# A change to a kernel

A Trainium2 kernel in raw Bass. Each change is traced through the code before it is run; then its result is given, and at the end why.

## The inputs

From the reference program:

~~~python
kernel_name = 'mk_adaln_d2_jaxref_r8_0219d5'
~~~

The reference program's inputs, by name, type and shape:

~~~text
L0_attn_x: float32 [8, 512, 128]
L0_attn_norm1_g: float32 [128]
L0_attn_norm1_b: float32 [128]
L0_attn_qkv_w: float32 [384, 128]
L0_attn_proj_w: float32 [128, 128]
L0_attn_proj_b: float32 [128]
L0_attn_norm2_g: float32 [128]
L0_attn_norm2_b: float32 [128]
L0_attn_fc1_w: float32 [512, 128]
L0_attn_fc1_b: float32 [512]
L0_attn_fc2_w: float32 [128, 512]
L0_attn_fc2_b: float32 [128]
L0_ffn_Wg: float32 [8, 128, 512]
L0_ffn_Wu: float32 [8, 128, 512]
L0_ffn_Wd: float32 [8, 512, 128]
L0_c: float32 [8, 128]
L0_wmod: float32 [128, 768]
L1_attn_Wqkv: float32 [128, 384]
L1_attn_Wout: float32 [128, 128]
L1_attn_head_scales: float32 [8]
L1_attn_head_dirs: float32 [8, 3]
L1_ffn_Wq: float32 [16, 64, 128]
L1_ffn_Wk: float32 [16, 64, 128]
L1_ffn_Wv: float32 [8, 64, 128]
L1_ffn_Ws: float32 [16, 8, 128]
L1_ffn_Wd: float32 [16, 8, 128]
L1_ffn_Wo: float32 [8, 128, 64]
L1_c: float32 [8, 128]
L1_wmod: float32 [128, 768]
~~~

## The kernel

This version passes the check below. Parts that the changes do not touch are left out, as marked.

~~~python
from contextlib import ExitStack
import concourse.bass as bass
from concourse import mybir
F32 = mybir.dt.float32
F32R = mybir.dt.float32r
BF16 = mybir.dt.bfloat16
ALU = mybir.AluOpType
ACT = mybir.ActivationFunctionType
X_AXIS = mybir.AxisListType.X
P = 128
NB = 8
T = 512
NT = T // P
H0, D0 = 16, 8
NJ = 4
NE = 8
H1, D1 = 8, 16
HS, DS = 16, 64
NP = HS // 2
VW = DS + 1
# ... lines 21 to 30 stand in the diff
BIG = 3.0e38
MASKED = -1.0e30
SA0, CA0, GA0, SB0, CB0, GB0, SA1, CA1, GA1, SB1, CB1, GB1 = range(12)
LNS = 6
N1, N2 = NT * H1, NT * HS
A1 = 7
E1 = A1 + N1 + 3
MARKS = {"load": 1, "attn0": 24, "moe_in": 3, "experts": NE * NJ, "attn1": E1 + 6, "gates": 13,
# ... lines 39 to 45 stand in the diff
    return n - by_vector(n, by_v)
def by_vector(n, by_v):
    return sum(m < n for m in by_v)
def head_steps():
    steps = [("queries", 0), ("queries", 1)]
    for m in range(N2):
# ... lines 52 to 83 stand in the diff
def weight(name, m):
    return HEAD1_SHARE if name == "attn1" and A1 < m <= E1 else FINISH_SHARE if name == "finish" else 1
def mark_of(k):
    return k + 1 if k < BEGIN else k + 1 - BEGIN if k < FINISH_AT else (k - FINISH_AT) // 2 + 1 if k < CLOSE_AT else k + 1 - CLOSE_AT
def step_of(k):
    return (*HEAD_STEPS[k], TURN[k]) if 0 <= k < len(HEAD_STEPS) else ("rest", 0, 0)
def build(nc, a, row_table, out):
    ctx = ExitStack()
    with ctx:
        def sb(name, shape, dt=F32):
            return ctx.enter_context(nc.sbuf_tensor(name, shape, dt))
        def sem(name, per=0):
            s = ctx.enter_context(nc.semaphore(name))
            return s, per
# ... lines 98 to 102 left out
        head_of16 = sb("head_of16", [P, H1])
# ... lines 104 to 114 left out
        Wd = sb("Wd", [P, 2, NJ, P])
        W1 = sb("W1", [P, 3 * P])
        Wout = sb("Wout", [P, P])
        WqT = sb("WqT", [P, HS * DS])
# ... lines 119 to 125 stand in the diff
        rows1b = sb("rows1b", [P, P])
        HQ = HS // NQ
        xin = sb("xin", [P, NT, P])
# ... lines 129 to 183 left out
        eq = part(1024, [2 * NT * HS, NE])
        cand = part(2048, [2 * NT * HS, NE])
        oh1 = part(3072, [2 * NT * HS, NE])
        oh2 = part(4096, [2 * NT * HS, NE])
        top = sb("top", [P, 2, 2 * NT * HS])
        pick = sb("pick", [P, 2 * NT * HS])
        sigd = sb("sigd", [P, 2, NT * HS])
# ... lines 191 to 197 stand in the diff
        keys = sb("keys", [P, HS, T], F32R)
        q_high = sb("q_high", [P, 3, HS // 2, P], F32R)
        q_low = sb("q_low", [P, 3, HS // 2, P], F32R)
# ... lines 201 to 214 stand in the diff
            return t[:, :].rearrange("p (i c) -> p i c", i=NT)
        def wait(eng, s, b, k):
            number, offset = b
            k += offset * s[1]
            if not (isinstance(number, int) and number * s[1] + k <= 0):
                eng.wait_ge(s[0], number * s[1] + k)
# ... lines 221 to 229 left out
        rows1b_in = sem("rows1b_in", 16)
        table_out = sem("table_out")
        experts_in = [sem("experts_even", 48 * NE // 2), sem("experts_odd", 48 * NE // 2)]
# ... lines 233 to 258 left out
        fc1_ps = sem("fc1_ps", NJ)
        hid_r = sem("hid_r", NJ)
# ... lines 261 to 266 left out
        gu_g = sem("gu_g", NE * NJ)
        gu_u = sem("gu_u", NE * NJ)
        silu_r = sem("silu_r", NE * NJ)
        act_r = sem("act_r", NE * NJ)
        down_ps = sem("down_ps", NE * NJ)
# ... lines 272 to 300 left out
        masko_r = sem("masko_r", 1)
        pv_ps = sem("pv_ps", NT)
        pv_r = sem("pv_r", NT)
        vprod_r = sem("vprod_r", by_pool(NQ * NT, VALUES_V))
        vprod_v = sem("vprod_v", len(VALUES_V))
        vals_r = sem("vals_r", NQ * NT)
        k_ps = sem("k_ps", NP)
        kh_r = sem("kh_r", HS)
        ks_r = sem("ks_r", NP)
# ... lines 310 to 330 stand in the diff
        raw_qkv = part(0, [3, P])
        raw_proj = part(384, [P])
        raw_fc1 = part(512, [4, P])
# ... lines 334 to 337 left out
        raw_wo = part(4096, [4, P])
# ... lines 339 to 360 left out
        turns = ([(raw_qkv[:, i, :], qkvT[:, i * P:(i + 1) * P]) for i in range(3)]
                 + [(raw_proj, projT[:, :])]
                 + [(raw_fc1[:, i, :], fc1T[:, i * P:(i + 1) * P]) for i in range(4)]
                 + [(raw_fc2[:, i, :], fc2T[:, i, :]) for i in range(4)]
# ... lines 365 to 371 stand in the diff
        def schedule(stages, work):
            running = {}
            def marks_of(parts):
                return [(name, b, m) for name, b, *some in parts for m in (some[0] if some else range(1, MARKS[name] + 1))]
# ... lines 376 to 394 left out
        def program(eng, stages):
            def of(names, b, offset=0):
                return [(name, (b, offset)) for name in names]
            def after_heads(b, offset=0):
                return [("finish", (b, offset)), ("values", (b, offset + 1), range(1, CLOSE_BEHIND + 1)), ("close", (b, offset)),
                        ("values", (b, offset + 1), range(CLOSE_BEHIND + 1, BEGIN_BEHIND + 1)), ("begin", (b, offset + 1)),
                        ("values", (b, offset + 1), range(BEGIN_BEHIND + 1, MARKS["values"] + 1))]
            schedule(stages, [(of(FRONT_A, 0), []), (of(("experts",), 0), []),
                              (of(FRONT_B, 0), []), (of(FRONT_A, 1) + of(("experts",), 1), of(("values", "begin"), 0))])
            second = eng.alloc_register("second")
            with eng.Fori(1, NB - 1) as b:
                schedule(stages, [(of(("heads",), b, -1), of(FRONT_B, b) + of(FRONT_A, b, 1))])
                eng.reg_mov(second, b)
                c = eng.snap(second, min_val=1, max_val=NB - 2)
                schedule(stages, [(of(("experts",), c, 1), after_heads(c, -1))])
            last = NB - 1
            schedule(stages, [(of(("heads",), last - 1), of(FRONT_B, last)),
                              (after_heads(last, -1), []), (of(("heads", "finish", "close"), last), [])])
        def queries_of(bank_k, odd):
            return bank_k[DS * odd:DS * odd + DS, :].rearrange("p (a t) -> p a t", a=4)
        def own_half(part, j, odd):
            return part[DS * odd:DS * odd + DS, j % 3, :, :].rearrange("p (a o) t -> p a o t", o=2)[:, :, odd, :]
        def other_half(part, j, odd):
            return part[DS - DS * odd:2 * DS - DS * odd, j % 3, :, :].rearrange("p (a o) t -> p a o t", o=2)[:, :, odd, :]
        def value_piece(n):
            i, q = n // NQ, n % NQ
# ... lines 421 to 431 stand in the diff
                             (3, a["L0_attn_norm2_b"]), (8, a["L0_attn_fc2_b"])):
                sp.dma_start(col_rows[row:row + 1, :], src.rearrange("(o p) -> o p", o=1)).then_inc(small_in[0], 16)
            sp.dma_start(col_rows[4:8, :], a["L0_attn_fc1_b"].rearrange("(j p) -> j p", p=P)).then_inc(small_in[0], 16)
            for i in range(NT):
                sp.dma_start(proj_b_row[:, i, :], a["L0_attn_proj_b"].rearrange("(o p) -> o p", o=1)).then_inc(small_in[0], 16)
            sp.dma_start(crow[0], a["L0_c"]).then_inc(small_in[0], 16)
            sp.dma_start(crow[1], a["L1_c"]).then_inc(small_in[0], 16)
            sp.dma_start(scales, a["L1_attn_head_scales"].rearrange("(o h) -> o h", o=1)).then_inc(small_in[0], 16)
            sp.wait_ge(const_g[0], 3)
            sp.dma_start(dirs.rearrange("o (h d) -> o h d", h=H1)[:, :, 0:3],
                         a["L1_attn_head_dirs"].rearrange("(o h) d -> o h d", o=1)).then_inc(small_in[0], 16)
            sp.dma_start(wmod[0], a["L0_wmod"]).then_inc(small_in[0], 16)
            sp.dma_start(wmod[1], a["L1_wmod"]).then_inc(small_in[0], 16)
            sp.wait_ge(setup_done[0], 1)
            sp.dma_start(row_table, rtab.rearrange("b m c -> b (m c)")).then_inc(table_out[0], 16)
            def expert(b, e):
                wait(sp, down_ps, b, NJ * (e - 1) if e >= 2 else 0)
                sp.dma_start(Wg[:, e % 2, :], a["L0_ffn_Wg"][e, :, :]).then_inc(experts_in[e % 2][0], 16)
                sp.dma_start(Wu[:, e % 2, :], a["L0_ffn_Wu"][e, :, :]).then_inc(experts_in[e % 2][0], 16)
                sp.dma_start(Wd[:, e % 2, :, :], a["L0_ffn_Wd"][e, :, :].rearrange("(j p) c -> p j c", p=P)).then_inc(experts_in[e % 2][0], 16)
            def experts(b):
# ... lines 453 to 456 left out
            def load(b):
                wait(sp, x3_r, b, 0)
                sp.dma_start(xin[:, :, :], a["L0_attn_x"][bass.ds(b[0] + b[1], 1), :, :].rearrange("o (i p) c -> p (o i) c", p=P)).then_inc(x_in[0], 16)
                if isinstance(b[0], int) and sum(b) == 0:
                    sp.wait_ge(table_out[0], 16)
                sp.dma_start(rows0[:, :, :].rearrange("p m c -> p (m c)"), row_table[bass.ds(b[0] + b[1], 1), 0:3 * P].to_broadcast([P, 3 * P])).then_inc(x_in[0], 16)
                wait(sp, WoutG_r, b, 0)
                sp.dma_start(rows1a[:, :], row_table[bass.ds(b[0] + b[1], 1), 3 * P:4 * P].to_broadcast([P, P])).then_inc(rows1a_in[0], 16)
                expert(b, 0)
# ... lines 466 to 481 stand in the diff
            g.memset(ident[:, :], 0.0)
            g.memset(dirs, 0.0)
# ... lines 484 to 486 left out
            g.memset(head_of16[:, :], 1.0)
# ... lines 488 to 493 left out
            g.memset(nmax[:, :], 0.0).then_inc(const_g[0], 3)
# ... lines 495 to 516 left out
            def attn0(b):
# ... lines 518 to 523 left out
                g.tensor_tensor(x2g, x2[:, :, :], rows0[:, 2:3, :].to_broadcast([P, NT, P]), ALU.mult).then_inc(x2g_r[0], 1)
                wait(g, x2g_r, b, 1)
                wait(g, x_in, b, 32)
                g.tensor_tensor(xg[:, :, :], x2g, xin[:, :, :], ALU.add).then_inc(xg_r[0], 1)
# ... lines 528 to 531 left out
            def attn1(b):
# ... lines 533 to 536 left out
                for h in range(H1 // 2, H1):
                    g.tensor_tensor(k1z[:, h, :], k1T, head_of16[:, h:h + 1].to_broadcast([P, T]), ALU.mult).then_inc(k1z_r[1][0], 1)
                wait(g, rows1a_in, b, 16)
                wait(g, out1_ps, b, 0)
                g.tensor_tensor(WoutG[:, :], Wout[:, :], rows1a[:, :], ALU.mult).then_inc(WoutG_r[0], 1)
# ... lines 542 to 544 left out
            def gates(b):
                yield 2
                for r in range(2):
                    wait(g, topk_v, b, 2 + 5 * r)
                    g.tensor_tensor(cand, eq, first_wins[:, :].unsqueeze(1).to_broadcast([P, 2 * NT * HS, NE]), ALU.mult).then_inc(topk_g[0], 1)
# ... lines 550 to 558 left out
                g.tensor_tensor(w1, o1h, sig[:, 0, :].unsqueeze(2).to_broadcast([P, half, NE]), ALU.mult).then_inc(mix_g[0], 1)
                g.tensor_tensor(w2, o2h, sig[:, 1, :].unsqueeze(2).to_broadcast([P, half, NE]), ALU.mult).then_inc(mix_g[0], 1)
                wait(g, mix_g, b, 2)
                g.tensor_tensor(mixf, w1, w2, ALU.add).then_inc(mix_g[0], 1)
# ... lines 563 to 569 stand in the diff
                        if n >= NPROD:
                            wait(g, vals_r, b, n - NPROD + 1)
# ... lines 572 to 601 stand in the diff
                for i in range(src_tiles):
                    last = pe.transpose(dst[:, i * P:(i + 1) * P], src(i), ident[:, :])
                return last
# ... lines 605 to 630 left out
            def ln_turn(b, n, dst):
                wait(pe, ln_n, b, n + 1)
                transposes(dst, lambda i: nrm[:, i, :]).then_inc(ln_T[0], 1)
# ... lines 634 to 690 left out
            def experts(b):
# ... lines 692 to 782 left out
            def values(b):
                wait(pe, pT_r, b, 0)
                wait(pe, oa_r, b, 0)
                for n in range(NQ * NT):
                    if n == 0:
                        for i in range(2):
                            pe.matmul((TB, OB)[i][:, :], hdT[:, i * P:(i + 1) * P], WvT[:, :], start=True, stop=True).then_inc(pv_ps[0], 1)
                    if n % NQ == 0 and n // NQ in (1, 2):
# ... lines 791 to 796 stand in the diff
                        if p < 2:
                            wait(pe, hdB_r, b, 1)
# ... lines 799 to 801 left out
                        pe.matmul((TB, OB)[p % 2][:, :], WkT[:, p * P:(p + 1) * P], hdB[:, :], start=True, stop=True).then_inc(k_ps[0], 1)
# ... lines 803 to 806 left out
            def heads(b):
                wait(pe, ks_r, b, NP)
                yield from steps(b, BEGIN, FINISH_AT)
            def finish(b):
                yield from steps(b, FINISH_AT, CLOSE_AT)
            def close(b):
                yield from steps(b, CLOSE_AT, len(HEAD_STEPS) + 1)
            def steps(b, first, end):
                for k in range(first, end):
# ... lines 816 to 824 stand in the diff
                        last.then_inc(s_ps[0], 1)
                    if kind == "head":
# ... lines 827 to 829 left out
                        if h2 == 0:
                            wait(pe, q_both, b, j + 1)
# ... lines 832 to 847 stand in the diff
                    kind, m, turn = step_of(k - 3)
                    if kind == "head":
                        i, h = m // HS, m % HS
                        if m == 0:
                            wait(pe, vals_r, b, NQ * NT)
                        if h % GROUP == 0 and m >= GROUP:
                            wait(pe, oa_r, b, m // GROUP)
# ... lines 855 to 865 left out
        def _(s):
# ... lines 867 to 873 left out
            s.dma_start(raw_wo.rearrange("p i (a d) -> p (i a) d", a=2), a["L1_ffn_Wo"].rearrange("e f d -> f e d")).then_inc(raw_in[0], 16)
# ... lines 875 to 882 left out
            def ln_out(b, n, dst, src, scale, bias):
                wait(s, ln_T, b, n)
                s.activation(dst, src, ACT.Identity, scale=scale, bias=bias).then_inc(ln_evac[0], 1)
            def attn0(b):
# ... lines 887 to 891 left out
                for k in range(2):
                    wait(s, emin_r, b, 2 + k)
                    s.activation(kexp[:, 2 * k:2 * k + 2, :], kmin[:, 2 * k:2 * k + 2, :], ACT.Exp).then_inc(eexp_r[0], 1)
                    s.activation(v0[:, 2 * k:2 * k + 2, 0:P], (F2, F3)[k][:, :].rearrange("p (i c) -> p i c", i=2)[:, :, P:2 * P], ACT.Copy).then_inc(v0_r[0], 1)
                yield 11
                wait(s, att0_T, b, 1)
                s.activation(attT[:, :], F1[:, :], ACT.Copy).then_inc(attT0_r[0], 1)
# ... lines 899 to 911 left out
            def experts(b):
# ... lines 913 to 919 left out
            def attn1(b):
# ... lines 921 to 924 left out
                s.activation(q1T[:, :], F0[:, :], ACT.Copy).then_inc(q1_r[0], 1)
                wait(s, qkv1_ps, b, 3)
                s.activation(v1[:, :, :, 0:D1], F3[:, :].rearrange("p (i h d) -> p i h d", i=NT, h=H1), ACT.Copy).then_inc(v1_r[0], 1)
                wait(s, k1_r, b, 1)
                for h in range(H1 // 2):
                    s.activation(k1z[:, h, :], k1T, ACT.Copy, scale=head_of16[:, h:h + 1]).then_inc(k1z_r[0][0], 1)
                yield A1
                for n in range(N1 + 2):
                    if n >= 2:
# ... lines 934 to 936 left out
                        s.activation(p1T[:, m % 2, 0:w], F3[:, 0:w], ACT.Copy).then_inc(p1T_r[0], 1)
# ... lines 938 to 946 left out
                s.activation(attT[:, :], F0[:, :], ACT.Copy).then_inc(attT1_r[0], 1)
# ... lines 948 to 962 left out
            def values(b):
                wait(s, vals_r, b, 0)
                for n in range(NQ * NT):
                    if n == 0 or n % NQ == NQ // 2:
                        for i in (0, 1) if n == 0 else (n // NQ + 1,) if 1 <= n // NQ < NT - 1 else ():
                            wait(s, pv_ps, b, i + 1)
                            if i >= 2:
                                wait(s, vals_r, b, NQ * (i - 1))
                            s.activation(pv[:, i % 2, :], (TB, OB, S0, S1)[i][:, :], ACT.Copy).then_inc(pv_r[0], 1)
                    if n % 4 == 3:
                        p = n // 4
                        wait(s, k_ps, b, p + 1)
                        for odd in range(2):
                            r = DS * odd
                            s.activation(keys[r:r + DS, 2 * p + odd, :], (TB, OB)[p % 2][r:r + DS, :], ACT.Copy).then_inc(kh_r[0], 1)
# ... lines 978 to 986 stand in the diff
                    yield n + 1
            def begin(b):
                yield from steps(b, 0, BEGIN)
            def heads(b):
                yield from steps(b, BEGIN, FINISH_AT)
            def finish(b):
                yield from steps(b, FINISH_AT, CLOSE_AT)
            def close(b):
                yield from steps(b, CLOSE_AT, len(HEAD_STEPS) + 1)
            def steps(b, first, end):
                for k in range(first, end):
                    kind, m, _ = step_of(k - 4)
# ... lines 999 to 1007 stand in the diff
                        s.activation(prT[:, m % 2, :], TB[:, :], ACT.Copy).then_inc(pT_r[0], 1)
                    kind, x, _ = step_of(k - 2)
                    if kind == "queries":
                        wait(s, ql_r, b, x + 1)
                        for part in (q_high, q_low):
                            for odd in range(2):
                                last = s.activation(other_half(part, x, odd), own_half(part, x, odd), ACT.Copy)
                        last.then_inc(q_both[0], 1)
                    kind, x, turn = step_of(k)
                    bank_k = (S0, S1)[turn % 2]
                    if kind == "queries":
                        wait(s, s_ps, b, turn)
                        for odd in range(2):
                            last = s.activation(own_half(q_high, x, odd), queries_of(bank_k, odd), ACT.Copy)
                        last.then_inc(s_out[0], 1)
                    if kind == "head":
                        wait(s, nmax_r, b, x + 1)
                        if x >= 2:
                            wait(s, p_T, b, x - 1)
# ... lines 1027 to 1037 stand in the diff
                     "values": values, "begin": begin,
                        "heads": heads, "finish": finish, "close": close})
        @block.vector
        def _(v):
# ... lines 1042 to 1045 left out
            v.tensor_tensor(sdirs.rearrange("o (h d) -> o h d", h=H1), dirs.rearrange("o (h d) -> o h d", h=H1),
                            scales.unsqueeze(2).to_broadcast([1, H1, D1]), ALU.mult).then_inc(const_v[0], 3)
# ... lines 1048 to 1052 left out
            for l in range(2):
                last = v.tensor_tensor(csil[l], crow[l], crec[l], ALU.mult)
            last.then_inc(const_v[0], 2)
            for n in range((NTURN + 3) // 4):
                part = turns[4 * n:4 * n + 4]
                v.wait_ge(setup_pe[0], n + 1)
                for i, (_, dst) in enumerate(part):
# ... lines 1060 to 1065 stand in the diff
            n = (NTURN + 3) // 4
            v.wait_ge(setup_pe[0], n + 1)
            v.tensor_copy(stage[:, 6, 0:2 * NB], bank[2][:, 0:2 * NB])
            v.tensor_copy(cols[:, :], bank[2][:, 2 * NB:2 * NB + 9])
            v.wait_ge(const_g[0], 12)
            v.tensor_tensor(bias_m, bank[3][:, 0:P], block16, ALU.mult).then_inc(setup_v[0], 1)
            v.wait_ge(setup_v[0], n + 1)
            v.scalar_tensor_tensor(out=bias_m, in0=ident[:, :], scalar=D1 ** -0.5, in1=bias_m, op0=ALU.mult, op1=ALU.add).then_inc(setup_v[0], 1)
# ... lines 1074 to 1077 left out
            def floor_gate(g, s, w, k):
                v.tensor_scalar(s, g, 0.0, 2.0, ALU.is_ge, ALU.mult).then_inc(setup_v[0], 1)
                v.wait_ge(setup_v[0], k + 1)
                v.tensor_scalar(s, s, -1.0, None, ALU.add).then_inc(setup_v[0], 1)
                v.wait_ge(setup_v[0], k + 2)
                v.tensor_tensor(w, g, s, ALU.mult).then_inc(setup_v[0], 1)
# ... lines 1084 to 1086 left out
                v.tensor_tensor(g, w, s, ALU.mult).then_inc(setup_v[0], 1)
# ... lines 1088 to 1103 left out
            def stats_of(b, n, src):
# ... lines 1105 to 1113 left out
                v.tensor_scalar(vareps[:, :], mv[:, :, 1], EPS_LN, None, ALU.add).then_inc(ln_eps[0], 1)
# ... lines 1115 to 1119 left out
            def attn0(b):
                wait(v, x5_r, b, 0)
                v.tensor_scalar(modA[:, :], mod[:, bass.ds(b[0] + b[1], 1), :].rearrange("p o m -> p (o m)"), 1.0, None, ALU.mult).then_inc(modA_r[0], 1)
# ... lines 1123 to 1128 left out
                v.tensor_tensor(h0m, nrm[:, :, :], rows0[:, 1:2, :].to_broadcast([P, NT, P]), ALU.mult).then_inc(h0m_r[0], 1)
                wait(v, h0m_r, b, 1)
                v.tensor_tensor(h0[:, :, :], h0m, rows0[:, 0:1, :].to_broadcast([P, NT, P]), ALU.add).then_inc(h0_r[0], 1)
# ... lines 1132 to 1191 left out
            def experts(b):
# ... lines 1193 to 1199 left out
            def attn1(b):
# ... lines 1201 to 1214 left out
                for n in range(N1 + 3):
# ... lines 1216 to 1219 left out
                    if n < N1:
# ... lines 1221 to 1224 left out
                        v.tensor_reduce(nmax1[:, n % 2:n % 2 + 1], (F0, F2)[n % 2][:, 0:w], X_AXIS, ALU.max, negate=True).then_inc(nmax1_r[0], 1)
# ... lines 1226 to 1229 left out
                v.reciprocal(rden1[:, :, :], o1[:, :, :, D1]).then_inc(rden1_r[0], 1)
                wait(v, rden1_r, b, 1)
                v.tensor_tensor(att[:, :, :].rearrange("p i (h d) -> p i h d", h=H1), o1[:, :, :, 0:D1],
                                rden1[:, :, :].unsqueeze(3).to_broadcast([P, NT, H1, D1]), ALU.mult).then_inc(att1_r[0], 1)
# ... lines 1234 to 1236 left out
                v.tensor_tensor(x5[:, :, :], tiles(F2), x4[:, :, :], ALU.add).then_inc(x5_r[0], 1)
# ... lines 1238 to 1242 left out
            def gates(b):
# ... lines 1244 to 1249 left out
                v.tensor_reduce(top[:, 0, :], g, X_AXIS, ALU.max).then_inc(topk_v[0], 1)
                for r in range(2):
# ... lines 1252 to 1259 left out
                    v.tensor_reduce(pick[:, :], cand, X_AXIS, ALU.max).then_inc(topk_v[0], 1)
# ... lines 1261 to 1264 left out
                    if r == 0:
                        wait(v, topk_v, b, 4)
                        v.scalar_tensor_tensor(out=g, in0=oh1, scalar=-BIG, in1=g, op0=ALU.mult, op1=ALU.add).then_inc(topk_v[0], 1)
                        yield 6
                        wait(v, topk_v, b, 5)
                        v.tensor_reduce(top[:, 1, :], g, X_AXIS, ALU.max).then_inc(topk_v[0], 1)
                        yield 7
                wait(v, sig_e, b, 1)
                v.tensor_scalar(sigd[:, :, :], sigd[:, :, :], 1.0, None, ALU.add).then_inc(sig_v[0], 1)
                wait(v, sig_v, b, 1)
# ... lines 1275 to 1286 stand in the diff
                        if n >= NPROD:
                            wait(v, vals_r, b, n - NPROD + 1)
                        v.tensor_tensor(*value_piece(n), ALU.mult).then_inc(vprod_v[0], 1)
                    if n >= 1:
                        m = n - 1
                        i, q = m // NQ, m % NQ
                        if m not in values_v(b):
                            wait(v, vprod_r, b, by_pool(m + 1, values_v(b)))
                        else:
                            wait(v, vprod_v, b, by_vector(m + 1, values_v(b)))
                        v.tensor_reduce(vals[:, i, HQ * q:HQ * q + HQ, 0:DS], prod[:, m % NPROD, :].rearrange("p (h d e) -> p h d e", h=HQ, e=NE), X_AXIS, ALU.add).then_inc(vals_r[0], 1)
                    if n % 4 == 3:
                        p = n // 4
                        for odd in range(2):
                            r = DS * odd
                            wait(v, kh_r, b, 2 * p + odd + 1)
                            last = v.tensor_tensor(keys[DS - r:2 * DS - r, 2 * p + odd, :], (TB, OB)[p % 2][r:r + DS, :], keys[r:r + DS, 2 * p + odd, :], ALU.subtract)
                        last.then_inc(ks_r[0], 1)
                    yield n + 1
# ... lines 1306 to 1312 stand in the diff
                yield from steps(b, FINISH_AT, CLOSE_AT)
# ... lines 1314 to 1358 stand in the diff
                     "values": values, "begin": begin,
                        "heads": heads, "finish": finish, "close": close})
NAMES = ['L0_attn_x', 'L0_attn_norm1_g', 'L0_attn_norm1_b', 'L0_attn_qkv_w', 'L0_attn_proj_w', 'L0_attn_proj_b',
# ... lines 1362 to 1364 left out
         'L1_ffn_Wo', 'L1_c', 'L1_wmod']
def kernel(**inputs):
    import numpy as _np
# ... lines 1368 to 1374 stand in the diff
        arrays[f"in_{name}"] = x
        aps[name] = nc.dram_tensor(f"in_{name}", x.shape, _mybir.dt.from_np(x.dtype), kind="ExternalInput").ap()
    out = nc.dram_tensor("out_0", (NB, T, P), F32, kind="ExternalOutput").ap()
    row_table = nc.dram_tensor("row_table", (NB, 5 * P), F32, kind="Internal").ap()
# ... lines 1379 to 1381 left out
~~~

## The check

Each version is built for the chip and then run in the instruction-level simulator with its race detector on. The run must end, and the outputs must be finite and agree with the reference within bounds. A version can fail by a data race, a semaphore race, a deadlock, NaN or inf, wrong values, a read of memory that it has not written, or a refusal by the build. The simulator fills memory that was never written with NaN and refuses most reads of bytes that still belong to an earlier tile.

## Change 1, to the kernel above

~~~diff
--- before.py
+++ after.py
@@ -21,10 +21,13 @@
 NQ = 8
 GROUP = 4
 NG = HS // GROUP
+TG = 8
+OGN = P // TG
+HALF = OGN // 2
 QUERIES_AT = (8, 11)
-PIECES_AT = 5
-PIECES_BY = 2
-MIXED_AT = 20
+MIXED_AT = (9, 10)
+RESULT_AT = 12
+BUILD_BEFORE = 4
 HEAD1_SHARE, FINISH_SHARE = 0.35, 1.6
 NPROD = 3
 EPS_LN, EPS_ATTN = 1e-5, 1e-6
@@ -39,7 +42,6 @@
          "values": NQ * NT + 1}
 VALUES_V = [n for n in range(NQ * NT) if n % 4 == 3]
 LAST_VALUES_V = [n for n in range(NQ * NT) if n % 2]
-OUTPUTS_V = [n for n in range(NQ * NT) if n // NQ == NT - 1 and n % 2]
 def values_v(b):
     return LAST_VALUES_V if isinstance(b[0], int) and sum(b) == NB - 1 else VALUES_V
 def by_pool(n, by_v):
@@ -52,32 +54,24 @@
         i, h = m // HS, m % HS
         if i < NT - 1 and h in QUERIES_AT:
             steps.append(("queries", 2 * (i + 1) + QUERIES_AT.index(h)))
-        if m >= HS + MIXED_AT and (m - MIXED_AT) % HS == 0:
-            steps.append(("mixed", (m - MIXED_AT) // HS - 1))
-        if m >= HS + MIXED_AT + 2 and (m - MIXED_AT - 2) % HS == 0:
-            steps.append(("result", (m - MIXED_AT - 2) // HS - 1))
+        if i >= 1 and h in MIXED_AT:
+            steps.append(("mixed", 2 * (i - 1) + MIXED_AT.index(h)))
+        if i >= 1 and h == RESULT_AT:
+            steps.append(("result", i - 1))
         steps.append(("head", m))
-    last = len(steps) - 1
-    steps += [("rest", 0)] * 4 + [("mixed", NT - 2), ("rest", 0), ("result", NT - 2)] + [("rest", 0)] * 6
-    steps += [("mixed", NT - 1), ("rest", 0), ("result", NT - 1)]
-    at = {step: k for k, step in enumerate(steps)}
-    pieces = {}
-    for n in range(NQ * NT):
-        i, q = n // NQ, n % NQ
-        m = (i + 1) * HS + PIECES_AT + PIECES_BY * q
-        if i == NT - 1:
-            k = last + 6 + q
-        else:
-            k = at["head", m] if m < N2 else last + m - N2 + 1
-        pieces[k] = n
-    return steps, pieces, last + 1
-HEAD_STEPS, PIECE_AT, FINISH_AT = head_steps()
-PIECE_STEP = {n: k for k, n in PIECE_AT.items()}
+    end = len(steps)
+    steps += [("rest", 0)] * 6 + [("mixed", 2 * (NT - 1)), ("mixed", 2 * NT - 1), ("rest", 0), ("result", NT - 1)]
+    return steps, end
+HEAD_STEPS, FINISH_AT = head_steps()
+STEP_AT = {step: k for k, step in enumerate(HEAD_STEPS) if step[0] != "rest"}
 TURN = [sum(kind != "rest" for kind, _ in HEAD_STEPS[:k + 1]) for k in range(len(HEAD_STEPS))]
 NTURNS = TURN[-1]
+COPIED = [sum(kind not in ("rest", "result") for kind, _ in HEAD_STEPS[:k + 1]) for k in range(len(HEAD_STEPS))]
+NCOPIED = COPIED[-1]
+BUILD_AT = {STEP_AT["mixed", 2 * i] - BUILD_BEFORE: i for i in range(NT)}
 MARKS["begin"] = BEGIN = 2
 MARKS["heads"] = FINISH_AT - BEGIN
-CLOSE_AT = HEAD_STEPS.index(("mixed", NT - 1))
+CLOSE_AT = STEP_AT["mixed", 2 * (NT - 1)]
 MARKS["finish"] = (CLOSE_AT - FINISH_AT + 1) // 2
 MARKS["close"] = len(HEAD_STEPS) + 1 - CLOSE_AT
 CLOSE_BEHIND, BEGIN_BEHIND = 4, 28
@@ -119,7 +113,8 @@
         WkT = sb("WkT", [P, HS * DS])
         WvT = sb("WvT", [P, NE * DS])
         gatesT = sb("gatesT", [P, 2 * P])
-        WoT = sb("WoT", [P, NJ, P])
+        WoT = sb("WoT", [DS, NE, P])
+        WoG = sb("WoG", [DS, NE, P])
         mod = sb("mod", [P, NB, 12])
         rows0 = sb("rows0", [P, 3, P])
         rows1a = sb("rows1a", [P, P])
@@ -191,7 +186,7 @@
         sig = sb("sig", [P, 2, NT * HS])
         mixv = sb("mixv", [P, NT, HS, NE])
         masko = sb("masko", [P, NT, HS, NE])
-        maskB = sb("maskB", [P, NT, HS, NE])
+        maskR = sb("maskR", [P, NT * OGN, NE])
         pv = sb("pv", [P, 2, NE * DS])
         prod = sb("prod", [P, NPROD, HS * NE * DS // NQ])
         vals = sb("vals", [P, NT, HS, VW])
@@ -201,14 +196,15 @@
         nmax = sb("nmax", [P, 2])
         pr = sb("pr", [P, 2, T])
         prT = sb("prT", [P, 2, T])
-        oa = sb("oa", [P, 2, HS, VW])
-        rden = sb("rden", [P, 2, HS])
-        coef = sb("coef", [P, 2, HS, NE])
-        ym = sb("ym", [P, NE * DS])
-        ymT = sb("ymT", [P, NJ, P])
-        resc = sb("resc", [P, P])
-        resg = sb("resg", [P, P])
+        oa = sb("oa", [P, HS, VW])
+        rden = sb("rden", [P, HS])
+        on = sb("on", [P, HS, DS])
+        onR = sb("onR", [P, OGN, DS])
+        spread = sb("spread", [P, OGN, NE * TG])
+        ymT = sb("ymT", [DS, NE, P])
         xout = sb("xout", [P, NT, P])
+        mask_rows = nc.dram_tensor("mask_rows", (NT * P, HS * NE), F32, kind="Internal").ap()
+        out_rows = nc.dram_tensor("out_rows", (NT, P, HS * DS), F32, kind="Internal").ap()
         bank = [ctx.enter_context(nc.psum_tensor(f"bank{i}", [P, T], F32)) for i in range(8)]
         F0, F1, F2, F3, S0, S1, TB, OB = bank
         def tiles(t):
@@ -310,21 +306,22 @@
         ql_r = sem("ql_r", 2 * NT)
         q_both = sem("q_both", 2 * NT)
         s_ps = sem("s_ps", NTURNS)
-        s_out = sem("s_out", NTURNS)
+        s_out = sem("s_out", NCOPIED)
         nmax_r = sem("nmax_r", N2)
         p_T = sem("p_T", N2)
         pT_r = sem("pT_r", N2)
         hdB_r = sem("hdB_r", 1)
-        maskB_r = sem("maskB_r", 1)
+        mask_out = sem("mask_out", 16)
+        mask_in = sem("mask_in", 16)
+        spread_r = sem("spread_r", NT)
         xcopy_r = sem("xcopy_r", 1)
         o_ps = sem("o_ps", NT * NG)
         oa_r = sem("oa_r", NT * NG)
         rden_r = sem("rden_r", NT)
-        coef_r = sem("coef_r", NT)
-        oprod_r = sem("oprod_r", by_pool(NQ * NT, OUTPUTS_V))
-        oprod_v = sem("oprod_v", len(OUTPUTS_V))
-        ym_r = sem("ym_r", NQ * NT)
-        resg_r = sem("resg_r", NT)
+        on_r = sem("on_r", NT)
+        on_out = sem("on_out", 16 * NT)
+        onR_in = sem("onR_in", 16 * NT)
+        WoG_r = sem("WoG_r", 1)
         xout_r = sem("xout_r", NT)
         stored = sem("stored", 16)
         block = ctx.enter_context(nc.Block())
@@ -365,7 +362,7 @@
                  + [(raw_wq[:, i, :], WqT[:, i * P:(i + 1) * P]) for i in range(8)]
                  + [(raw_wk[:, i, :], WkT[:, i * P:(i + 1) * P]) for i in range(8)]
                  + [(raw_wv[:, i, :], WvT[:, i * P:(i + 1) * P]) for i in range(4)]
-                 + [(raw_wo[:, i, :], WoT[:, i, :]) for i in range(4)]
+                 + [(raw_wo[:, i, :], WoT[:, 2 * i:2 * i + 2, :]) for i in range(4)]
                  + [(raw_gates[:, i, :], gatesT[:, i * P:(i + 1) * P]) for i in range(2)]
                  + [(wq1, wq1T)])
         NTURN = len(turns)
@@ -421,11 +418,6 @@
             return (prod[:, n % NPROD, :].rearrange("p (h d e) -> p h d e", h=HQ, e=NE),
                     pv[:, i % 2, :].rearrange("p (e d) -> p d e", e=NE).unsqueeze(1).to_broadcast([P, HQ, DS, NE]),
                     mixv[:, i, HQ * q:HQ * q + HQ, :].unsqueeze(2).to_broadcast([P, HQ, DS, NE]))
-        def output_piece(n):
-            i, q = n // NQ, n % NQ
-            return (prod[:, n % NPROD, :].rearrange("p (d h) -> p d h", h=HS),
-                    oa[:, i % 2, :, 0:DS].rearrange("p h d -> p d h"),
-                    coef[:, i % 2, :, q].unsqueeze(1).to_broadcast([P, DS, HS]))
         @block.sync
         def _(sp):
             for row, src in ((0, a["L0_attn_norm1_g"]), (1, a["L0_attn_norm1_b"]), (2, a["L0_attn_norm2_g"]),
@@ -466,16 +458,37 @@
                 expert(b, 1)
                 yield 1
             def values(b):
+                wait(sp, masko_r, b, 1)
+                wait(sp, mask_in, b, 0)
+                sp.dma_start(mask_rows.rearrange("(i p) c -> p i c", p=P), masko[:, :, :, :].rearrange("p i h e -> p i (h e)")).then_inc(mask_out[0], 16)
+                wait(sp, mask_out, b, 16)
+                wait(sp, spread_r, b, 0)
+                sp.dma_start(maskR[:, :, :], mask_rows.rearrange("(n t) (h e) -> (t h) n e", t=TG, e=NE)).then_inc(mask_in[0], 16)
                 yield NQ * NT // 2
-                wait(sp, xout_r, b, 0)
+                wait(sp, WoG_r, b, 0)
                 sp.dma_start(rows1b[:, :], row_table[bass.ds(b[0] + b[1], 1), 4 * P:5 * P].to_broadcast([P, P])).then_inc(rows1b_in[0], 16)
                 yield MARKS["values"]
+            def head_rows(b, i):
+                wait(sp, on_r, b, i + 1)
+                wait(sp, onR_in, b, 16 * i)
+                sp.dma_start(out_rows[i, :, :], on[:, :, :].rearrange("p h d -> p (h d)")).then_inc(on_out[0], 16)
+                wait(sp, on_out, b, 16 * (i + 1))
+                wait(sp, s_ps, b, TURN[STEP_AT["mixed", 2 * i - 1]] if i else 0)
+                sp.dma_start(onR[:, :, :], out_rows[i, :, :].rearrange("(g t) (h d) -> (t h) g d", t=TG, d=DS)).then_inc(onR_in[0], 16)
+            def heads(b):
+                for i in range(NT - 1):
+                    yield mark_of(STEP_AT["head", HS * i + HS - 1] + 4)
+                    head_rows(b, i)
+                yield MARKS["heads"]
+            def finish(b):
+                yield MARKS["finish"]
+                head_rows(b, NT - 1)
             def close(b):
                 yield MARKS["close"] - 1
                 wait(sp, xout_r, b, NT)
                 sp.dma_start(out[bass.ds(b[0] + b[1], 1), :, :].rearrange("o (i p) c -> p (o i) c", p=P), xout[:, :, :]).then_inc(stored[0], 16)
                 yield MARKS["close"]
-            program(sp, {"load": load, "experts": experts, "values": values, "close": close})
+            program(sp, {"load": load, "experts": experts, "values": values, "heads": heads, "finish": finish, "close": close})
             sp.wait_ge(stored[0], 16 * NB)
         @block.gpsimd
         def _(g):
@@ -563,7 +576,6 @@
                 yield MARKS["gates"]
             def values(b):
                 wait(g, mix_g, b, 3)
-                wait(g, ym_r, b, 0)
                 for n in range(NQ * NT):
                     if n not in values_v(b):
                         wait(g, pv_r, b, n // NQ + 1)
@@ -572,30 +584,12 @@
                         g.tensor_tensor(*value_piece(n), ALU.mult).then_inc(vprod_r[0], 1)
                     yield n + 1
             def heads(b):
-                wait(g, vals_r, b, NQ * NT)
-                wait(g, maskB_r, b, 1)
-                yield from mixing(b, BEGIN, FINISH_AT)
-            def finish(b):
-                yield from mixing(b, FINISH_AT, CLOSE_AT)
-            def mixing(b, first, end):
-                for i in range(NT):
-                    if not first <= PIECE_STEP[NQ * (i + 1) - 1]:
-                        continue
-                    if first <= PIECE_STEP[NQ * i] < end:
-                        yield mark_of(PIECE_STEP[NQ * i] - 3)
-                        wait(g, rden_r, b, i + 1)
-                        g.tensor_tensor(coef[:, i % 2, :, :], maskB[:, i, :, :], rden[:, i % 2, :].unsqueeze(2).to_broadcast([P, HS, NE]), ALU.mult).then_inc(coef_r[0], 1)
-                        wait(g, coef_r, b, i + 1)
-                    for q in range(NQ):
-                        n = NQ * i + q
-                        if first <= PIECE_STEP[n] < end:
-                            if n not in OUTPUTS_V:
-                                if n >= NPROD:
-                                    wait(g, ym_r, b, n - NPROD + 1)
-                                g.tensor_tensor(*output_piece(n), ALU.mult).then_inc(oprod_r[0], 1)
-                            yield mark_of(max(PIECE_STEP[n] - 2, first))
+                wait(g, rows1b_in, b, 16)
+                wait(g, s_ps, b, 0)
+                g.tensor_tensor(WoG[:, :, :], WoT[:, :, :], rows1b[0:DS, :].unsqueeze(1).to_broadcast([DS, NE, P]), ALU.mult).then_inc(WoG_r[0], 1)
+                yield MARKS["heads"]
             program(g, {"attn0": attn0, "moe_in": moe_in, "attn1": attn1, "gates": gates, "values": values,
-                        "heads": heads, "finish": finish})
+                        "heads": heads})
         @block.tensor
         def _(pe):
             def transposes(dst, src, src_tiles=NT):
@@ -791,6 +785,7 @@
                         i = n // NQ + 1
                         if i == 2:
                             wait(pe, s_out, b, 0)
+                            wait(pe, xout_r, b, 0)
                         pe.matmul((S0, S1)[i % 2][:, :], hdT[:, i * P:(i + 1) * P], WvT[:, :], start=True, stop=True).then_inc(pv_ps[0], 1)
                     if n % 4 == 2:
                         p = n // 4
@@ -816,9 +811,14 @@
                     kind, x, turn = step_of(k)
                     bank_k = (S0, S1)[turn % 2]
                     if kind != "rest" and turn > 2:
-                        wait(pe, s_out, b, turn - 2)
-                        if HEAD_STEPS[TURN.index(turn - 2)][0] == "queries":
-                            wait(pe, ql_r, b, HEAD_STEPS[TURN.index(turn - 2)][1] + 1)
+                        before = TURN.index(turn - 2)
+                        what, y = HEAD_STEPS[before]
+                        if what == "result":
+                            wait(pe, xout_r, b, y + 1)
+                        else:
+                            wait(pe, s_out, b, COPIED[before])
+                        if what == "queries":
+                            wait(pe, ql_r, b, y + 1)
                     if kind == "queries":
                         for p in range(4):
                             last = pe.matmul(bank_k[:, p * P:(p + 1) * P], WqT[:, (4 * (x % 2) + p) * P:(4 * (x % 2) + p + 1) * P], hdB[:, (x // 2) * P:(x // 2 + 1) * P], start=True, stop=True)
@@ -832,16 +832,21 @@
                         pe.matmul(bank_k[:, :], q_high[:, j % 3, h2, :], keys[:, h, :], start=True, stop=False)
                         pe.matmul(bank_k[:, :], q_low[:, j % 3, h2, :], keys[:, h, :], start=False, stop=True).then_inc(s_ps[0], 1)
                     if kind == "mixed":
-                        wait(pe, ym_r, b, NQ * (x + 1))
-                        transposes(bank_k, lambda j: ym[:, j * P:(j + 1) * P]).then_inc(s_ps[0], 1)
+                        wait(pe, onR_in, b, 16 * (x // 2 + 1))
+                        wait(pe, spread_r, b, x // 2 + 1)
+                        for g in range(HALF):
+                            n = HALF * (x % 2) + g
+                            last = pe.matmul(bank_k[0:DS, g * NE * TG:(g + 1) * NE * TG], onR[:, n, :], spread[:, n, :], start=True, stop=True)
+                        last.then_inc(s_ps[0], 1)
                     if kind == "result":
-                        wait(pe, s_out, b, TURN[HEAD_STEPS.index(("mixed", x))])
-                        for j in range(NJ):
-                            last = pe.matmul(bank_k[:, 0:P], ymT[:, j, :], WoT[:, j, :], start=(j == 0), stop=(j == NJ - 1))
+                        wait(pe, s_out, b, COPIED[STEP_AT["mixed", 2 * x + 1]])
+                        wait(pe, WoG_r, b, 1)
+                        for e in range(NE):
+                            last = pe.matmul(bank_k[:, 0:P], ymT[:, e, :], WoG[:, e, :], start=(e == 0), stop=(e == NE - 1))
                         last.then_inc(s_ps[0], 1)
                     kind, m, turn = step_of(k - 2)
                     if kind == "head":
-                        wait(pe, s_out, b, turn)
+                        wait(pe, s_out, b, COPIED[k - 2])
                         if m >= 1:
                             wait(pe, pT_r, b, m)
                         transposes(TB, lambda j: pr[:, m % 2, j * P:(j + 1) * P]).then_inc(p_T[0], 1)
@@ -978,9 +983,6 @@
                     if n == 0:
                         wait(s, ql_r, b, 0)
                         s.activation(hdB[:, :], hdT[:, :], ACT.Copy).then_inc(hdB_r[0], 1)
-                        wait(s, coef_r, b, 0)
-                        wait(s, masko_r, b, 1)
-                        s.activation(maskB[:, :, :, :].rearrange("p i h e -> p (i h e)"), masko[:, :, :, :].rearrange("p i h e -> p (i h e)"), ACT.Copy).then_inc(maskB_r[0], 1)
                     if n == NQ * NT // 2:
                         wait(s, stored, b, 0)
                         s.activation(xout[:, :, :], x5[:, :, :], ACT.Copy).then_inc(xcopy_r[0], 1)
@@ -999,9 +1001,9 @@
                     if kind == "head" and m % GROUP == GROUP - 1:
                         c, i = m // GROUP, m // HS
                         wait(s, o_ps, b, c + 1)
-                        if c % NG == 0 and i >= 2:
-                            wait(s, ym_r, b, NQ * (i - 1))
-                        s.activation(oa[:, i % 2, GROUP * (c % NG):GROUP * (c % NG + 1), :].rearrange("p h d -> p (h d)"), OB[:, 0:GROUP * VW], ACT.Copy).then_inc(oa_r[0], 1)
+                        if c % NG == 0:
+                            wait(s, on_r, b, i)
+                        s.activation(oa[:, GROUP * (c % NG):GROUP * (c % NG + 1), :].rearrange("p h d -> p (h d)"), OB[:, 0:GROUP * VW], ACT.Copy).then_inc(oa_r[0], 1)
                     kind, m, _ = step_of(k - 2)
                     if kind == "head":
                         wait(s, p_T, b, m + 1)
@@ -1027,11 +1029,11 @@
                         s.activation(pr[:, x % 2, :], bank_k[:, :], ACT.Exp, bias=nmax[:, x % 2:x % 2 + 1]).then_inc(s_out[0], 1)
                     if kind == "mixed":
                         wait(s, s_ps, b, turn)
-                        s.activation(ymT[:, :, :].rearrange("p j t -> p (j t)"), bank_k[:, :], ACT.Copy).then_inc(s_out[0], 1)
-                    if kind == "result":
-                        wait(s, s_ps, b, turn)
-                        wait(s, xout_r, b, x)
-                        s.activation(resc[:, :], bank_k[:, 0:P], ACT.Copy).then_inc(s_out[0], 1)
+                        if x % 2 == 0:
+                            wait(s, xout_r, b, x // 2)
+                        to = ymT[:, :, P // 2 * (x % 2):P // 2 * (x % 2 + 1)].rearrange("d e (g t) -> d g e t", t=TG)
+                        of = bank_k[0:DS, :].rearrange("d (g e t) -> d g e t", g=HALF, e=NE)
+                        s.activation(to, of, ACT.Copy).then_inc(s_out[0], 1)
                     if k + 1 == end or mark_of(k + 1) > mark_of(k):
                         yield mark_of(k)
             program(s, {"attn0": attn0, "moe_in": moe_in, "experts": experts, "attn1": attn1, "gates": gates,
@@ -1060,6 +1062,9 @@
                     src = bank[n % 2][:, i * P:(i + 1) * P]
                     if 12 <= 4 * n + i < 20:
                         last = v.tensor_scalar(dst, src, DS ** -0.5, None, ALU.mult)
+                    elif 32 <= 4 * n + i < 36:
+                        for odd in range(2):
+                            last = v.tensor_copy(dst[:, odd, :], src[DS * odd:DS * odd + DS, :])
                     else:
                         last = v.tensor_copy(dst, src)
                 last.then_inc(setup_v[0], 1)
@@ -1275,12 +1280,12 @@
                 v.reciprocal(sig[:, :, :], sigd[:, :, :]).then_inc(sig_v[0], 1)
                 yield 12
                 wait(v, topk_v, b, 9)
-                wait(v, maskB_r, b, 0)
+                wait(v, mask_out, b, 0)
                 v.tensor_tensor(masko[:, :, :, :].rearrange("p i h e -> p (i h) e"), oh1[:, half:n, :], oh2[:, half:n, :], ALU.add).then_inc(masko_r[0], 1)
                 yield MARKS["gates"]
             def values(b):
                 wait(v, mix_g, b, 3)
-                wait(v, ym_r, b, 0)
+                wait(v, oa_r, b, 0)
                 for n in range(NQ * NT + 1):
                     if n in values_v(b):
                         wait(v, pv_r, b, n // NQ + 1)
@@ -1306,7 +1311,6 @@
             def begin(b):
                 yield from steps(b, 0, BEGIN)
             def heads(b):
-                wait(v, rows1b_in, b, 16)
                 wait(v, xcopy_r, b, 1)
                 yield from steps(b, BEGIN, FINISH_AT)
             def finish(b):
@@ -1314,45 +1318,38 @@
             def close(b):
                 yield from steps(b, CLOSE_AT, len(HEAD_STEPS) + 1)
             def steps(b, first, end):
-                def piece(n):
-                    if n not in OUTPUTS_V:
-                        wait(v, oprod_r, b, by_pool(n + 1, OUTPUTS_V))
-                    else:
-                        if n >= NPROD:
-                            wait(v, ym_r, b, n - NPROD + 1)
-                        v.tensor_tensor(*output_piece(n), ALU.mult).then_inc(oprod_v[0], 1)
-                        wait(v, oprod_v, b, by_vector(n + 1, OUTPUTS_V))
-                    if n % NQ == 0:
-                        wait(v, s_ps, b, TURN[HEAD_STEPS.index(("mixed", n // NQ - 1))] if n else 0)
-                    v.tensor_reduce(ym[:, (n % NQ) * DS:(n % NQ + 1) * DS], prod[:, n % NPROD, :].rearrange("p (d h) -> p d h", h=HS), X_AXIS, ALU.add).then_inc(ym_r[0], 1)
-                def out_tile(i):
-                    wait(v, s_out, b, TURN[HEAD_STEPS.index(("result", i))])
-                    v.tensor_tensor(resg[:, :], resc[:, :], rows1b[:, :], ALU.mult).then_inc(resg_r[0], 1)
-                    wait(v, resg_r, b, i + 1)
-                    v.tensor_tensor(xout[:, i, :], resg[:, :], xout[:, i, :], ALU.add).then_inc(xout_r[0], 1)
                 for k in range(first, end):
+                    kind, m, _ = step_of(k - 1)
+                    if kind == "result":
+                        wait(v, s_ps, b, TURN[k - 1])
+                        v.tensor_tensor(xout[:, m, :], (S0, S1)[TURN[k - 1] % 2][:, 0:P], xout[:, m, :], ALU.add).then_inc(xout_r[0], 1)
+                    kind, m, turn = step_of(k)
+                    if kind == "head":
+                        wait(v, s_ps, b, turn)
+                        if m >= 2:
+                            wait(v, s_out, b, COPIED[STEP_AT["head", m - 2]])
+                        v.tensor_reduce(nmax[:, m % 2:m % 2 + 1], (S0, S1)[turn % 2][:, :], X_AXIS, ALU.max, negate=True).then_inc(nmax_r[0], 1)
+                    kind, m, turn = step_of(k - 1)
+                    if kind == "queries":
+                        wait(v, s_out, b, COPIED[k - 1])
+                        for odd in range(2):
+                            last = v.tensor_tensor(own_half(q_low, m, odd), queries_of((S0, S1)[turn % 2], odd), own_half(q_high, m, odd), ALU.subtract)
+                        last.then_inc(ql_r[0], 1)
                     kind, m, _ = step_of(k - 4)
                     if kind == "head" and m % HS == HS - 1:
                         i = m // HS
                         wait(v, oa_r, b, NG * (i + 1))
-                        v.reciprocal(rden[:, i % 2, :], oa[:, i % 2, :, DS]).then_inc(rden_r[0], 1)
-                    kind, m, _ = step_of(k - 1)
-                    if kind == "result":
-                        out_tile(m)
-                    kind, m, turn = step_of(k)
-                    if kind == "head":
-                        wait(v, s_ps, b, turn)
-                        if m >= 2:
-                            wait(v, s_out, b, TURN[HEAD_STEPS.index(("head", m - 2))])
-                        v.tensor_reduce(nmax[:, m % 2:m % 2 + 1], (S0, S1)[turn % 2][:, :], X_AXIS, ALU.max, negate=True).then_inc(nmax_r[0], 1)
-                    kind, m, turn = step_of(k - 1)
-                    if kind == "queries":
-                        wait(v, s_out, b, turn)
-                        for odd in range(2):
-                            last = v.tensor_tensor(own_half(q_low, m, odd), queries_of((S0, S1)[turn % 2], odd), own_half(q_high, m, odd), ALU.subtract)
-                        last.then_inc(ql_r[0], 1)
-                    if k in PIECE_AT:
-                        piece(PIECE_AT[k])
+                        v.reciprocal(rden[:, :], oa[:, :, DS]).then_inc(rden_r[0], 1)
+                        wait(v, rden_r, b, i + 1)
+                        wait(v, on_out, b, 16 * i)
+                        v.tensor_tensor(on[:, :, :], oa[:, :, 0:DS], rden[:, :].unsqueeze(2).to_broadcast([P, HS, DS]), ALU.mult).then_inc(on_r[0], 1)
+                    if k in BUILD_AT:
+                        i = BUILD_AT[k]
+                        wait(v, mask_in, b, 16)
+                        wait(v, s_ps, b, TURN[STEP_AT["mixed", 2 * i - 1]] if i else 0)
+                        v.tensor_tensor(spread[:, :, :].rearrange("p g (e t) -> p (g e) t", t=TG),
+                                        maskR[:, OGN * i:OGN * i + OGN, :].rearrange("p g e -> p (g e)").unsqueeze(2).to_broadcast([P, OGN * NE, TG]),
+                                        head_of16[:, :].unsqueeze(1).to_broadcast([P, OGN * NE, TG]), ALU.mult).then_inc(spread_r[0], 1)
                     if k + 1 == end or mark_of(k + 1) > mark_of(k):
                         yield mark_of(k)
             program(v, {"attn0": attn0, "moe_in": moe_in, "experts": experts, "attn1": attn1, "gates": gates,
@@ -1368,7 +1365,7 @@
     import concourse.bacc as _bacc
     from concourse import mybir as _mybir
     from concourse.bass_utils import run_bass_kernel_spmd as _run
-    nc = _bacc.Bacc("TRN2", target_bir_lowering=False, num_devices=1)
+    nc = _bacc.Bacc("TRN2", target_bir_lowering=False, num_devices=1, dynamic_dma_scratch_size=1024)
     arrays, aps = {}, {}
     for name in NAMES:
         x = _np.ascontiguousarray(inputs[name])
~~~

### Trace

1. Hunks in order.
- Constants: TG=8, OGN=16, HALF=8, new MIXED_AT and RESULT_AT. OUTPUTS_V is gone.
- `head_steps`: two "mixed" turns and one "result" per tile; COPIED, STEP_AT, BUILD_AT.
- SBUF: WoT reshaped; WoG, maskR, on, onR, spread new; oa and rden single-buffered; ym, coef, resc, resg gone. DRAM: mask_rows, out_rows.
- Semaphores: s_out now counts copies; seven new, six gone.
- Sync: mask and head-row DMAs. Gpsimd: WoG product.
- Tensor: mixed and result matmuls on S0/S1. Scalar: oa and ymT copies. Vector: setup copies, on, spread, xout.
- DMA scratch 1024.

2. Step list by hand. Queries are at k=0,1. Tile 0 is k=2..19 (head 15 at 19). Tile 1 is 20..40: mixed 0 at 30, mixed 1 at 32, result 0 at 36. Tile 2 is 41..61: mixed 51 and 53, result 57. Tile 3 is 62..80: mixed 71 and 73, result 76. FINISH_AT=81, mixed 6 and 7 at 87 and 88, result 3 at 90, CLOSE_AT=87. NTURNS is 8+64+8+4=84 and NCOPIED is 80. MARKS: finish 3, close 5. BUILD_AT is 26, 47, 67, 83.

3. Space. Added: WoT 2048, WoG 4096, ymT 2048, on, onR and spread 4096 each, 20480 B. Removed: oa 4160, rden 64, coef 1024, ym 2048, resc and resg 1024, 8320 B. Net growth is 12160 B per partition. The Trainium skill, on SBUF, names a 16 KiB per-partition descriptor scratch; `dynamic_dma_scratch_size=1024` appears to cut that by 15360 B, more than the growth. The printed DMAs all issue from sync and scalar, which do not use that ring. The absolute total cannot be formed.

4. Does WoT get the right rows? Turns: 3+1+4+4=12, wq 12..19, wk 20..27, wv 28..31, wo 32..35, matching `elif 32 <= 4 * n + i < 36`. Transposing raw_wo tile i puts (a d) on partitions; `src[DS * odd:DS * odd + DS, :]` moves expert 2i+odd to partitions 0..63. Both starts are quadrant starts, with one PSUM input.

5. The mixing arithmetic. maskR is read as `"(n t) (h e) -> (t h) n e"`; t steps 128 and h steps 8 over 16, so (t h) is one uniform stride. For onR, t steps 1024 and h steps 64, again uniform. Partition p is 16t+h. head_of16 has eight columns; by name and by its use for heads of width 16 it selects p//16, here t. So spread holds mask[t,h,e] in column (e,t) only, and the matmul sums h within a token. Output is 64 partitions by 64 columns, eight groups filling 512 columns, one bank. Each uses start=True and nothing accumulates between them. ymT column 64*(x%2)+8g+t is the token. The result sums e over WoG with start on e=0 only, and the gate on Wo's columns equals the old `resc * rows1b`.

6. S-bank reuse. Old code waited s_out for each turn; results are no longer copied by scalar. At turn t the tensor engine finds turn t-2: for a result it waits `xout_r, b, y + 1`, otherwise `COPIED[before]`, plus ql_r for queries. Result 0 at 36 is read by vector at k=37, and the second turn after it (k=38) waits for xout_r 1. At the batch edge the last result is unread by scalar; the added `wait(pe, xout_r, b, 0)` beside `s_out, b, 0` precedes the first write of S0/S1 in values. No bank conflict remains here.

7. oa, on, spread, ymT lifetimes. oa tile i's first copy waits `on_r, b, i`, so on i-1 has read it. on i waits `on_out, b, 16 * i`. onR's load waits `s_ps` of mixed 2i-1; for i=0, all the previous batch. spread i waits the same. ymT's even half waits `xout_r, b, x // 2`; at x=6 that is 3, result 2 at k=76. The DRAM pair is ordered by on_out and onR_in waits on sync, with one DMA in flight per semaphore, as the Trainium skill on DMA asks.

8. Removed `ym_r, b, 0` waits: is prod still guarded? Pieces 0..2 of a batch reuse slots of pieces 29..31. Both writers wait pv_r, and scalar's values starts with `wait(s, vals_r, b, 0)` before incrementing it. That closes it. vals is guarded by `wait(v, oa_r, b, 0)`, since oa copies follow the matmuls that read it.

9. masko, maskR, WoG. masko is rewritten after `mask_out, b, 0`; maskR is loaded after `spread_r, b, 0`; mask_rows after `mask_in, b, 0`. WoG is rewritten after `s_ps, b, 0`, all 84 turns of the earlier batch, and rows1b after `WoG_r, b, 0`. The first reader waits `WoG_r, b, 1`.

10. Sync ordering: can head_rows block the queue wrongly? For tile 0, on is made at k=23; sync yields `mark_of(23)`=22 and issues in the next mark, before mixed 0 at 30. Tile 2: on at 65, mixed at 71. Every wait points to earlier marks.

11. The last tile is different. `yield MARKS["finish"]` comes before `head_rows(b, NT - 1)` and no yield follows. The weight range `A1 < m <= E1` and `yield A1` before the head loop indicate that work belongs to the mark yielded after it, so this call belongs to no mark. Does it get issued? If the scheduler never resumes the generator after its last mark, mixed 6 waits onR_in 64 for ever. If the generator is run to its end at that mark, on 3 (k=84, mark 2) precedes it and mixed 6 follows in close. The deciding lines 376 to 394 are left out. The old gpsimd finish ended short of mark 7, so exhaustion was already handled; that fits both readings.

12. Remaining: vector's xout add has one PSUM input; gpsimd touches only SBUF; the ymT copy has three free dims. Vector's close loop reaches k=91, so result 3 is added before sync's `xout_r, b, NT`.

13. Weighing. All traced buffers, banks and counts close, as does the arithmetic. The riskiest new access is the single-bank result read by vector, closed by `wait(pe, xout_r, b, y + 1)`. The one open point is the trailing head_rows in finish, where a dropped call would mean a hang; nothing printed shows it dropped. A pass is forecast, with deadlock as the main alternative.

Verdict before the run: it passes the check (chance of passing: 66 in 100).

### Result

The version deadlocked.

~~~text
DeadlockException: Deadlock detected!
simulate(): machine quiescent with 6 timeline(s) still parked — deadlock:
  Core 0: ACT waits for PE, PE waits for SP, SP waits for DVE, DVE waits for ACT.
  The program has branches, so an instruction said to be still to come may never run.
  Core 0: ACT is stuck at I-8338 (RegisterAlu, just before kernel.py:1036): s_ps (Sem193) is 81 and must be >= 82. PE I-1856 (Matmult, kernel.py:833) adds 1 on each pass of its loop, and PE is stuck in that loop at I-3910; 249 more instructions would add to it.
  Core 0: PE is stuck at I-3910 (EventSemaphore, just before kernel.py:839): onR_in (Sem208) is 48 and must be >= 64. SP I-171 (DMACopy, kernel.py:477) adds 16 on each pass of its loop, and SP is stuck in that loop at I-12825; 8 more instructions would add to it.
  Core 0: SP is stuck at I-12825 (FusedRegOps, just before kernel.py:489): xout_r (Sem210) is 3 and must be >= 4. DVE I-11017 (TensorTensor, kernel.py:1325) adds 1 on each pass of its loop, and DVE is stuck in that loop at I-11600; 11 more instructions would add to it.
  Core 0: DVE is stuck at I-11600 (EventSemaphore, just before kernel.py:1203): silu_r (Sem149) is 71 and must be >= 72. ACT I-8270 (Activation, kernel.py:922) adds 1 on each pass of its loop, and ACT is stuck in that loop at I-8338; 31 more instructions would add to it.
  Core 0: PL is stuck at I-632 (TensorTensor, kernel.py:584): vals_r (Sem187) is 35 and must be >= 36. DVE I-11560 (TensorReduce, kernel.py:1302) adds 1 on each pass of its loop, and DVE is stuck in that loop at I-11600; 63 more instructions would add to it.
~~~

## Trying a fix

Step 11 named it: the call after `yield MARKS["finish"]` is never reached. `onR_in` stays at 48, three `head_rows` loads, so PE lacks 64 while SP already waits in `close` for `xout_r` 4. The call must belong to mark 3, before the last yield.

~~~diff
--- before.py
+++ after.py
@@ -482,6 +482,7 @@
                 yield MARKS["heads"]
             def finish(b):
+                yield MARKS["finish"] - 1
+                head_rows(b, NT - 1)
                 yield MARKS["finish"]
-                head_rows(b, NT - 1)
             def close(b):
                 yield MARKS["close"] - 1
~~~

`head_rows` now runs in mark 3 of `finish`. Vector makes the last `on` at k=84, mark 2, and mixed 6 reads `onR` at k=87 in `close`, so its waits point backwards and `onR_in` reaches 64 before `xout_r` 4 is asked. The other printed sync generators end on a yield. New ground is the last tile's result and the rest of the later batches, which the deadlock hid; values or a race there could still fail. Chance of passing: 85 in 100.

The patched version passed the check.

The run confirms that the last tile's load is issued and that no printed wait or later batch hid a second failure; the patched version was not run on a chip. The patch cures the fault: it adds no wait and gives up no part of the change. The head of `close`, before its first yield, looks like another place for the call, but no run tested it.

## Why change 1 failed

The deciding rule is a convention of this code: each stretch of work is closed by a later yield, so work behind a generator's yield of its stage's last mark, here `MARKS["finish"]`, has no mark and is not emitted. The scheduler's lines 376 to 394 are left out, so the rule cannot be read from them; the printed siblings fit it, and the runs bear it out. The message counts nine instructions on sync that add to `onR_in`, the one it names and "8 more". They are the three loads of `heads` in each of its three uses, in the loop, for `last - 1` and for `last`; the three uses of `finish` would have made twelve. Before the change sync had no `finish`, and gpsimd's `finish` left no work behind its last yield. A chip would hang too: PE's wait has no producer ahead of SP's blocked wait for `xout_r` 4, an unsatisfiable semaphore wait in the Trainium skill's page on debugging hangs (not run).

The trace in hindsight. Step 11 found the line and the consequence, then left it open: "that fits both readings". Its evidence, the old gpsimd `finish` ending short of mark 7, concerned a generator with no work after its last yield, so it could not show that trailing work is issued. Step 13 then said that all traced counts close, which that of `onR_in` does not, and forecast a pass.

Printed code leaned the other way. In sync, `load` and `values` put their work before the final yield, `heads` ends in `yield MARKS["heads"]`, and `close` yields `MARKS["close"] - 1`, works, and yields `MARKS["close"]`. Of the sync generators whose ends are printed, only `finish` has work behind its last mark. Step 10's "Every wait points to earlier marks" was checked for tiles 0 and 2, not for tile 3. The mark arithmetic of step 2 recounts correctly, and the patched version keeps `on` for tile 3 in mark 2 and mixed 6 in `close`.

To carry over. When a change adds a generator to a mark-driven schedule, check that no work stands after its final yield, by comparing it with the sibling generators, and count the emitted producers against each wait's target, the last tile included.
